# A change to a kernel

A Trainium2 kernel in raw Bass. Each change is traced through the code before it is run; then its result is given, and at the end why.

## The inputs

From the reference program:

~~~python
kernel_name = 'mk_xattn_ffn_d4_seqx_r4_7f59fb'
~~~

The reference program's inputs, by name, type and shape:

~~~text
x: float32 [4, 512, 512]
ctx_1024: float32 [4, 512, 256]
fside_BxSx2_0: float32 [4, 512, 2]
L0_xattn_in_proj_w: float32 [512, 256]
L0_xattn_conv_w: float32 [512, 4]
L0_xattn_conv_b: float32 [512]
L0_xattn_x_proj_w: float32 [48, 512]
L0_xattn_dt_proj_w: float32 [512, 16]
L0_xattn_dt_proj_b: float32 [512]
L0_xattn_A_log: float32 [512, 16]
L0_xattn_D: float32 [512]
L0_ffn_gate_W_packed: int32 [4096, 256]
L0_ffn_gate_scales: float32 [4096, 16]
L0_ffn_up_W_packed: int32 [4096, 256]
L0_ffn_up_scales: float32 [4096, 16]
L0_ffn_down_W_packed: int32 [512, 2048]
L0_ffn_down_scales: float32 [512, 128]
L1_xattn_Wq: float32 [512, 512]
L1_xattn_Wkv: float32 [256, 1024]
L1_xattn_Wout: float32 [512, 512]
L1_xattn_bout: float32 [512]
L1_ffn_w_gate: float32 [2048, 512]
L1_ffn_w_up: float32 [2048, 512]
L1_ffn_w_down: float32 [512, 2048]
L2_xattn_Wq: float32 [128, 256]
L2_xattn_bq: float32 [128]
L2_xattn_Wk: float32 [128, 256]
L2_xattn_bk: float32 [128]
L2_ffn_w1: float32 [2048, 512]
L2_ffn_g1: float32 [512]
L2_ffn_w2: float32 [2048, 512]
L2_ffn_g2: float32 [512]
L2_ffn_w3: float32 [512, 2048]
L2_ffn_g3: float32 [2048]
L3_xattn_in_proj_w: float32 [512, 256]
L3_xattn_conv_w: float32 [512, 1, 4]
L3_xattn_conv_b: float32 [512]
L3_xattn_x_proj_w: float32 [48, 512]
L3_xattn_dt_proj_w: float32 [512, 16]
L3_xattn_dt_proj_b: float32 [512]
L3_xattn_A_log: float32 [512, 16]
L3_xattn_D: float32 [512]
L3_ffn_W_gate: float32 [16, 512]
L3_ffn_W_qkv: float32 [1536, 512]
~~~

## The kernel

This version passes the check below. Parts that the changes do not touch are left out, as marked.

~~~python
from contextlib import ExitStack
import numpy as np
import concourse.bass as bass
from concourse import mybir
F32 = mybir.dt.float32
BF16 = mybir.dt.bfloat16
F16 = mybir.dt.float16
F32R = mybir.dt.float32r
I32 = mybir.dt.int32
ALU = mybir.AluOpType
ACT = mybir.ActivationFunctionType
AX = mybir.AxisListType
P = 128
B, L, D = 4, 512, 512
C = 256
NT = B * L // P
TB = L // P
KD = D // P
KC = C // P
BANK = 512
MAGIC = 1.5 * 2.0 ** 23
class Chain:
    def __init__(self, eng, sem):
        self.eng, self.sem, self.n, self.base = eng, sem, 0, 0
# ... lines 25 to 28 left out
    def settle(self):
        self.eng.wait_ge(self.sem, self.base + self.n)
# ... lines 31 to 33 left out
class Chip:
    def __init__(self, nc, ctx):
        self.nc, self.ctx, self.count = nc, ctx, 0
        self.X = self.sb("X", [P, NT, D])
        self.XN = self.sb("XN", [P, NT, D])
        self.ctxT = self.sb("ctxT", [P, KC, B * L])
        self.ident = self.sb("ident", [P, P])
        self.identb = self.sb("identb", [P, P], BF16)
        self.absmean = self.sb("absmean", [P, 6])
        self.loaded, self.stored = nc.alloc_semaphore("x_loaded"), nc.alloc_semaphore("output_stored")
        self.stores = 0
    def sb(self, name, shape, dt=F32, ctx=None):
        return (ctx or self.ctx).enter_context(self.nc.sbuf_tensor(name, shape, dt))
    def ps(self, name, shape, dt=F32, ctx=None):
        return (ctx or self.ctx).enter_context(self.nc.psum_tensor(name, shape, dt))
    def sem(self, name):
        return self.nc.alloc_semaphore(name)
# ... lines 51 to 54 left out
def stage_start(chip, x, ctx_dram):
    nc = chip.nc
    X, ctxT, ident = chip.X, chip.ctxT, chip.ident
    with ExitStack() as st:
# ... lines 59 to 61 left out
        s_one, s_id, s_idb = chip.sem("start_zero"), chip.sem("start_ident"), chip.sem("start_identb")
# ... lines 63 to 65 left out
        def _(sp):
            sp.dma_start(cn[:], ctx_dram.rearrange("b (t p) c -> p (b t) c", p=P)).then_inc(s_c, 16)
            sp.dma_start(X[:], x.rearrange("b (t p) c -> p (b t) c", p=P)).then_inc(chip.loaded, 16)
        @block.gpsimd
        def _(pool):
            pool.memset(ident[:], 0.0).then_inc(s_one, 1)
            pool.wait_ge(s_one, 1)
            pool.affine_select(out=ident[:], in_=ident[:], compare_op=ALU.not_equal, fill=1.0, base=0,
                               pattern=[[-1, P]], channel_multiplier=1).then_inc(s_id, 1)
# ... lines 75 to 98 left out
class Norm:
    def __init__(self, chip, name, st, eps=1e-5):
        self.chip, self.X, self.XN, self.eps = chip, chip.X, chip.XN, eps
        self.statistics = chip.sb(name + "_stats", [P, NT, 6], F32, st)
        self.mv = chip.sb(name + "_mv", [P, NT, 2], F32, st)
        self.std, self.rstd, self.shift = (chip.sb(f"{name}_{n}", [P, NT], F32, st) for n in ("std", "rstd", "shift"))
        self.epst = chip.sb(name + "_eps", [P, 1], F32, st)
        self.s_st, self.s_mv, self.s_eps, self.s_std, self.s_rs, self.s_sh, self.s_xa, self.s_xd = (
            chip.sem(f"{name}_{n}") for n in (
                "stats", "mv", "eps", "std", "rstd", "shift", "xn_act", "xn_dve"))
    def moments(self, dve):
        dve.memset(self.epst[:], self.eps).then_inc(self.s_eps, 1)
        dve.wait_ge(self.chip.loaded, 16)
        for t in range(NT):
            dve.bn_stats(self.statistics[:, t, :], self.X[:, t, :]).then_inc(self.s_st, 1)
        for t in range(NT):
            dve.wait_ge(self.s_st, t + 1)
# ... lines 116 to 151 left out
def stage_mamba(chip, name, bc_dram, in_w, conv_w, conv_b, x_w, dt_w, dt_b, a_log, d_skip):
    nc, X, XN, ctxT, ident = chip.nc, chip.X, chip.XN, chip.ctxT, chip.ident
    EB = in_w.shape[0] // P
    EH = EB // 2
    R = dt_w.shape[1]
# ... lines 157 to 160 left out
    with ExitStack() as st:
        def sb(n, shape, dt=F32):
            return chip.sb(f"{name}_{n}", shape, dt, st)
        def sem(n):
            return chip.sem(f"{name}_{n}")
# ... lines 166 to 172 left out
        NH, NA = 3, 3
        dB = [sb(f"dB{i}", [P, EH, L]) for i in range(2)]
        H = sb("H", [P, 2 * NH, L])
# ... lines 176 to 411 left out
        def _(pool):
            def add_error(b):
                pool.wait_ge(s_ln, b + 1)
                pool.wait_ge(s_err, b + 1)
                pool.tensor_tensor(delta[b % 2][:], delta[b % 2][:], du[b % 2][:], ALU.add).then_inc(s_log, 1)
# ... lines 417 to 437 left out
        def _(dve):
# ... lines 439 to 455 left out
            def softplus(b):
                dve.wait_ge(s_log, b + 1)
                dve.wait_ge(s_relu, (b + 1) * EB)
                dve.tensor_tensor(delta[b % 2][:], delta[b % 2][:], positive[:], ALU.add).then_inc(s_del, 1)
# ... lines 460 to 468 left out
            def add_y(b, t):
                dve.wait_ge(s_yt, b * TB + t + 1)
                at = X[:, b * TB + t, :]
                dve.tensor_tensor(at, at, bank("turn", b, t), ALU.add).then_inc(s_add, 1)
# ... lines 473 to 476 left out
            for b in range(B):
                for k in range(NU):
# ... lines 479 to 493 left out
                    dve.tensor_tensor_scan(ps_H[:], dA[:, 2 * n % NA, :], dB[n % 2][:, 0, :], 0.0,
                                           ALU.mult, ALU.add).then_inc(s_sc, 1)
# ... lines 496 to 498 left out
                    dve.tensor_tensor_scan(HP[n % NH], dA[:, (2 * n + 1) % NA, :], dB[n % 2][:, 1, :], 0.0,
                                           ALU.mult, ALU.add).then_inc(s_sc, 1)
# ... lines 501 to 508 left out
def transpose_norm(chip, name, xnT, preload=lambda sp: None):
    XN, ident = chip.XN, chip.ident
# ... lines 511 to 540 left out
def split_norm_transposed(chip, name, high, low, preload):
    XN, ident = chip.XN, chip.ident
# ... lines 543 to 579 left out
def stage_ffn4(chip, name, parked, ternary, gate_w, gate_s, up_w, up_s, down_w, down_s):
    nc, X, XN, ctxT, ident = chip.nc, chip.X, chip.XN, chip.ctxT, chip.ident
    F = gate_w.shape[0]
    G = F // 512
    R = 4
    NM = 3
# ... lines 586 to 588 left out
    with ExitStack() as st:
        def sb(n, shape, dt=F32):
            return chip.sb(f"{name}_{n}", shape, dt, st)
        def sem(n):
            return chip.sem(f"{name}_{n}")
# ... lines 594 to 597 left out
        s_V, s_park, s_back = sem("V"), sem("context_parked"), sem("context_back")
        def load(sp, g, first=False):
            for m, (w, s) in enumerate(((gate_w, gate_s), (up_w, up_s), (down_w, down_s))):
                at = bass.ds(g * 512, 512), bass.ds(g * 256, 256), bass.ds(g * NS, NS)
                src, ssrc = (w[at[0], :], s[at[0], :]) if m < 2 else (w[:, at[1]], s[:, at[2]])
                if not first:
                    sp.wait_ge(s_V, (g - 1) * 6 + 2 * m + 4)
                sp.dma_start(pk[m][:], src.rearrange("(r p) c -> p r c", p=P)).then_inc(s_pk[m], 16)
                sp.dma_start(sc[m][:], ssrc.rearrange("(r p) c -> p r c", p=P)).then_inc(s_pk[m], 16)
        def preload(sp):
            sp.dma_start(parked, ctxT[:]).then_inc(s_park, 16)
            load(sp, 0, first=True)
        split_norm_transposed(chip, name + "_xnT", xh, xl, preload)
        spare = ctxT[:].rearrange("p k (i c) -> p (k i) c", c=256)
# ... lines 612 to 619 left out
        V = [XN[:, m * R:(m + 1) * R, :] for m in range(NM)]
# ... lines 621 to 636 left out
        part, psum1, th = sb("part", [P, NT3, PIECES]), sb("part_sum", [P, NT3]), sb("threshold", [P, NT3, 2])
        ones = sb("ones", [P, P])
        s_one, s_aw, s_abs = sem("ones"), sem("absolute_loaded"), sem("absolute")
# ... lines 640 to 649 left out
        def _(sp):
# ... lines 651 to 661 left out
            sp.wait_ge(s_park, 16)
# ... lines 663 to 682 left out
            sp.dma_start(ctxT[:], parked).then_inc(s_back, 16)
            sp.wait_ge(s_back, 16)
        def dve_decode(dve, g, step, parked_wait=False):
            m, nib, op = step // 12, step // 6 % 2, step % 6
            unit, i = g * 6 + m * 2 + nib, nib
            if op == 0:
                dve.wait_ge(s_pk[m], 32 * (g + 1))
                dve.wait_ge(s_V, unit + 1)
                if parked_wait:
                    dve.wait_ge(s_park, 16)
# ... lines 693 to 699 left out
            elif op == 2:
                dve.wait_ge(s_code, 2 * unit + 2)
                dve.tensor_scalar(sgn[i], sign[i], -0.25, 1.0, ALU.mult, ALU.add).then_inc(s_sgn, 1)
            elif op == 3:
                dve.tensor_scalar(mag[i][:], code, 2.0, -8.0, ALU.mult, ALU.add).then_inc(s_mag, 1)
            elif op == 4:
                dve.wait_ge(s_mag, 3 * unit + 1)
                dve.scalar_tensor_tensor(out=mag[i][:], in0=code, scalar=-2.0, in1=mag[i][:],
                                         op0=ALU.add, op1=ALU.max).then_inc(s_mag, 1)
# ... lines 709 to 712 left out
        def normed_scales(dve, g, gb, m):
# ... lines 714 to 717 left out
            dve.tensor_reduce(power[:], expo[:].bitcast(F32), AX.X, ALU.max).then_inc(s_pow, 1)
# ... lines 719 to 721 left out
            dve.tensor_scalar(inv[:], power[:].bitcast(I32), -1.0, float((254 + W_UP) << 23), ALU.mult,
                              ALU.add).then_inc(s_pow, 1)
# ... lines 724 to 747 left out
        def _(pe):
# ... lines 749 to 773 left out
            def group(g, gb, prepare, first=False):
                for q in range(SLOTS):
# ... lines 776 to 787 left out
                    if 1 <= g <= NT3 and q == 2:
                        pe.wait_ge(s_one, 1)
# ... lines 790 to 812 left out
        def _(act):
            act.sem_inc(s_gel, 1)
            act.sem_inc(s_wt, 2)
            def group(g, gb, prepare, first=False):
                for q in range(SLOTS):
# ... lines 818 to 834 left out
                    if g < NT3:
                        act.wait_ge(s_aw, 16 * (n + 1))
                        act.activation(absolute, absolute, ACT.Abs, accum_out=part[:, g, q:q + 1]).then_inc(s_abs, 1)
# ... lines 838 to 874 left out
        def _(dve):
# ... lines 876 to 878 left out
            dve.memset(ones[:], 1.0).then_inc(s_one, 1)
            def fold(g, tc):
# ... lines 881 to 884 left out
                dve.tensor_tensor(x, x, ps_acc[:], ALU.add).then_inc(s_fold, 1)
            def thresholds(j):
# ... lines 887 to 891 left out
                dve.tensor_scalar(th[:, j, 0:1], mean, small, factor, ALU.add, ALU.mult).then_inc(s_thr, 1)
# ... lines 893 to 908 left out
            def group(g, gb, prepare, first=False):
                for q in range(SLOTS):
# ... lines 911 to 929 left out
                    if 1 <= g <= NT3 and q == 1:
                        dve.wait_ge(s_abs, PIECES * g)
                        dve.tensor_reduce(psum1[:, g - 1:g], part[:, g - 1, :], AX.X, ALU.add).then_inc(s_p1, 1)
# ... lines 933 to 957 left out
def stage_mix(chip, name, wq, bq, wk, bk):
    nc, X, XN, ctxT, ident = chip.nc, chip.X, chip.XN, chip.ctxT, chip.ident
    DH = wq.shape[0]
    with ExitStack() as st:
        def sb(n, shape, dt=F32):
            return chip.sb(f"{name}_{n}", shape, dt, st)
        def sem(n):
            return chip.sem(f"{name}_{n}")
        w_rows, wT, bias = sb("w_rows", [DH, 2, C]), sb("wT", [P, 2, KC, DH]), sb("bias", [DH, 2])
        qkT = sb("qkT", [DH, 2, L])
        rows = sb("rows", [P, TB, D])
# ... lines 969 to 977 left out
        s_rows, s_t, s_tc, s_o, s_f = (sem(n) for n in ("rows", "t", "t_copied", "out", "folded"))
# ... lines 979 to 985 left out
        def _(pool):
            norm.wait(pool)
            with pool.Fori(0, B) as b:
                pool.wait_ge(s_t, b * 8 + 1)
                pool.tensor_copy(rows[:], XN[:, bass.ds(b * TB, TB), :]).then_inc(s_rows, 1)
        @block.tensor
        def _(pe):
# ... lines 993 to 1006 left out
            with pe.Fori(0, B) as b:
# ... lines 1008 to 1018 left out
                for i in range(TB):
                    turn(b, i, rows)
# ... lines 1021 to 1051 left out
        def _(dve):
# ... lines 1053 to 1056 left out
            with dve.Fori(0, B) as b:
                for r in range(TB):
                    dve.wait_ge(s_e, b * TB + r + 1)
                    dve.tensor_reduce(top[:, r:r + 1], ps_e[:, r, :], AX.X, ALU.max, negate=True).then_inc(s_top, 1)
# ... lines 1061 to 1065 left out
                for l in range(TB):
                    dve.wait_ge(s_o, b * TB + l + 1)
                    x = X[:, bass.ds(b * TB + l, 1), :].rearrange("p o d -> p (o d)")
                    dve.tensor_tensor(x, x, ps_o[:, l % 2, :], ALU.add).then_inc(s_f, 1)
class Heads:
    def __init__(self, nc, name, hd, k_heads, chunks, causal):
        self.H, self.hd, self.KH, self.chunks, self.causal = 16, hd, k_heads, chunks, causal
        self.U = B * (D // hd) // self.H
        self.VH = k_heads
        self.scale = float(hd) ** -0.5
        self.ROWS = len(chunks[0]) * hd
        assert self.ROWS + 2 <= P
        self.q = nc.dram_tensor(name + "_q_parts", (self.U, 3, self.H * hd, L), BF16).ap()
# ... lines 1079 to 1085 stand in the diff
    VP = -(-V // 32) * 32
    G = P // VP
    HH = H // 2
    NB = 3
    UB = U // B
    dst = X if add else XN
    with ExitStack() as st:
        def sb(n, shape, dt=F32):
            return chip.sb(f"{name}_{n}", shape, dt, st)
# ... lines 1095 to 1103 stand in the diff
        mrow = [sb(f"max_rows{i}", [2 * HH, L], BF16) for i in range(2)]
        yT = sb("yT", [P, L])
        inv, y = sb("inv", [P, TB, G]), sb("y", [P, TB, G, hd])
        maskA = sb("mask_q", [P, P], BF16)
        NR = 3
        ps_a = chip.ps(name + "_a", [P, NR, 512], F32, st)
        ps_s = chip.ps(name + "_s", [P, NR, 512], F32, st)
        ps_v, ps_y = chip.ps(name + "_pv", [P, L], F32, st), chip.ps(name + "_turned", [P, TB, P], F32, st)
        heads_y = ps_y[:].rearrange("p q (g v) -> p q g v", g=G)
# ... lines 1113 to 1119 stand in the diff
        s_yc, s_yt = sem("y_copied"), sem("y_turned")
        s_mh, s_mt, s_mc, s_ms, s_ml = (sem(n) for n in ("m_parts", "m_turned", "m_copied", "m_stored", "m_loaded"))
        s_sp, s_cut = sem("m_high"), sem("cut")
        block = st.enter_context(nc.Block())
        UG = H // G
        def begins(u, g):
# ... lines 1126 to 1134 left out
            for g in range(g0 + 1, g1):
                for p in range(2):
                    group(g, p)
            group(g1, 0)
            group(g1, 1, last=True)
        def pairs(u, g, p):
# ... lines 1141 to 1193 stand in the diff
                        for j in range(2):
                            at = prob[p][e][:, j, (2 * p + j) * P:(2 * p + j + 1) * P]
                            m = pool.affine_select(out=at, in_=at, compare_op=ALU.is_ge, fill=0.0, base=0,
                                                   pattern=[[1, P]], channel_multiplier=-1)
                        m.then_inc(s_cut, 1)
                for u in range(U):
# ... lines 1200 to 1203 left out
        def _(pe):
            def logits(out, lhs, rhs, cols, mask, diag, rows0):
                for c in range(NCH):
                    k = rows0 if c == 0 else ROWS
                    pe_last = pe.matmul(out[:, cols], lhs(c, k), rhs(c, k), start=(c == 0),
                                        stop=(c == NCH - 1 and mask is None))
# ... lines 1210 to 1213 left out
            def A(u, g, half, e, j):
                i, h = u % NB, g * G + e
                kh = h if KH > 1 else 0
                if turned[0]:
                    pe.wait_ge(s_mc, turned[0])
                if half == 0 and e == 0:
                    pe.wait_ge(s_in[i], 16 * NIN * (u // NB + 1))
                qt = 2 * half + j
                n = (qt + 1) * P if hs.causal else L
                at = tile(u, g, half, e, j)
                pe.wait_ge(s_red, at + 1)
                logits(ps_a[:, at % NR, :],
                       lambda c, k: qS[i][c][0:k, h, qt * P:(qt + 1) * P],
                       lambda c, k: kS[i][c][0:k, kh, 0:n],
                       slice(0, n), maskA if hs.causal else None, slice(qt * P, (qt + 1) * P), ROWS).then_inc(s_a, 1)
            def QK(u, g, pair, e, j):
                i, h = u % NB, g * G + e
                kh = h if KH > 1 else 0
# ... lines 1232 to 1234 left out
                q0 = kt * P if hs.causal else 0
                logits(ps_s[:, at % NR, :],
                       lambda c, k: kS[i][c][0:k, kh, kt * P:(kt + 1) * P],
                       lambda c, k: qS[i][c][0:k, h, q0:L],
                       slice(q0, L), None, None, R0).then_inc(s_qk, 1)
            def PV(u, g, pair, j):
                i = u % NB
                if hs.causal:
                    pe.wait_ge(s_cut, (pairs(u, g, pair) + 1) * G)
                else:
                    pe.wait_ge(s_exp, tile(u, g, pair, G - 1, 1) + NR + 1)
                kt = 2 * pair + j
                q0 = kt * P if hs.causal else 0
                for e in range(G):
                    c = (g * G + e) * V if KH > 1 else 0
                    m = pe.matmul(ps_v[e * VP:(e + 1) * VP, q0:], vS[i][:, kt, c:c + VP], prob[pair][e][:, j, q0:],
# ... lines 1251 to 1287 left out
            def turn_max(n, reduced):
                pe.wait_ge(s_mh, n + 1)
                pe.wait_ge(s_red, reduced)
# ... lines 1291 to 1295 left out
            if hs.causal:
                pe.wait_ge(s_mask, 2)
            for u in range(-1, U):
                if u == 0:
                    pe.wait_ge(s_one, 2 * NB)
# ... lines 1301 to 1313 left out
        def _(act):
            def exp(u, g, pair, e, j):
                at = tile(u, g, pair, e, j)
                act.wait_ge(s_qk, at + 1)
                act.wait_ge(s_pv, pairs(u, g, pair) + 1)
                q0 = (2 * pair + j) * P if hs.causal else 0
                act.activation(prob[pair][e][:, j, q0:], ps_s[:, at % NR, q0:], ACT.Exp, scale=hs.scale).then_inc(s_exp, 1)
# ... lines 1321 to 1335 left out
            act.sem_inc(s_exp, NR)
            if parked:
                act.wait_ge(parked, 16)
# ... lines 1339 to 1350 left out
        def _(dve):
            dve.sem_inc(s_red, NR)
            dve.sem_inc(s_norm, 1)
            def red(u, g, half, e):
                h = g * G + e
                for j in range(2):
# ... lines 1357 to 1360 left out
                    dve.tensor_reduce(mx[u % 2][:, qt, h:h + 1], ps_a[:, at % NR, 0:n], AX.X, ALU.max,
                                      negate=True).then_inc(s_red, 1)
            def norm(u, ug):
                g = u * UG + ug
                dve.wait_ge(s_yt, g + 2)
                dve.reciprocal(inv[:], heads_y[:, :, :, hd]).then_inc(s_inv, 1)
                dve.wait_ge(s_inv, (2 if add else 1) * g + 1)
# ... lines 1368 to 1370 left out
                if add:
                    dve.tensor_tensor(y[:], heads_y[:, :, :, 0:hd], f, ALU.mult).then_inc(s_inv, 1)
                    dve.wait_ge(s_inv, 2 * g + 2)
                    dve.tensor_tensor(out, out, y[:], ALU.add).then_inc(s_norm, 1)
                else:
                    dve.tensor_tensor(out, heads_y[:, :, :, 0:hd], f, ALU.mult).then_inc(s_norm, 1)
# ... lines 1377 to 1385 left out
            def split_max(n):
                u, hh = n // 2, n % 2
                m = mx[u % 2][:, :, hh * HH:(hh + 1) * HH]
                dve.wait_ge(s_red, TB * HH * (n + 1) + NR)
# ... lines 1390 to 1400 left out
def rope_tables(chip, name, pos, freq, cosT, sinT, preload):
# ... lines 1402 to 1405 left out
    with ExitStack() as st:
        def sb(n, shape, dt=F32):
            return chip.sb(f"{name}_{n}", shape, dt, st)
        def sem(n):
            return chip.sem(f"{name}_{n}")
# ... lines 1411 to 1434 left out
        def _(act):
# ... lines 1436 to 1439 left out
            for i, out in enumerate((sinT, cosT)):
# ... lines 1441 to 1443 left out
        def _(dve):
# ... lines 1445 to 1447 left out
            for i in range(2):
# ... lines 1449 to 1452 left out
                ch.step(dve.tensor_scalar(ang[:], ps[:], i * PI / 2, None, ALU.add))
                ch.step(dve.tensor_scalar(turns[:], ang[:], 1 / (2 * PI), MAGIC, ALU.mult, ALU.add))
                ch.step(dve.tensor_scalar(turns[:], turns[:], -MAGIC, None, ALU.add))
                ch.step(dve.scalar_tensor_tensor(out=ang[:], in0=turns[:], scalar=-C1, in1=ang[:],
                                                 op0=ALU.mult, op1=ALU.add))
                ch.step(dve.scalar_tensor_tensor(out=ang[:], in0=turns[:], scalar=-C2, in1=ang[:],
                                                 op0=ALU.mult, op1=ALU.add))
                dve.tensor_scalar(ang[:], ang[:], 3.1415925, -3.1415925, ALU.min, ALU.max).then_inc(s_r, 1)
def stage_attention(chip, name, hs, pos, freq, wq, wkv, wout, bout):
    nc, X, XN, ctxT, ident = chip.nc, chip.X, chip.XN, chip.ctxT, chip.ident
    V = hs.hd + 1
    NH = D // hs.hd
    x_dram = nc.dram_tensor(name + "_x", (P, NT, D), F32).ap()
    s_park, s_back = chip.sem(name + "_x_parked"), chip.sem(name + "_x_back")
    def restore_x(sp):
# ... lines 1468 to 1473 stand in the diff
        def sem(n):
            return chip.sem(f"{name}_{n}")
        W, wv, s_w = {"q": sb("wq", [P, KD, D]), "k": sb("wk", [P, KC, D])}, sb("wv", [P, KC, D]), sem("w")
        cosT, sinT = sb("cos", [P, B, L]), sb("sin", [P, B, L])
        def load_weights(sp):
            sp.dma_start(x_dram, X[:]).then_inc(s_park, 16)
# ... lines 1480 to 1489 left out
        parts = [sb(f"parts{i}", [P, 3, L], BF16) for i in range(2)]
        vrow = [sb(f"vrow{i}", [P, NH, V]) for i in range(2)]
# ... lines 1492 to 1496 left out
        s_st = [sem(f"stored{i}") for i in range(2)]
        s_one, s_pv, s_vc = sem("ones"), sem("v"), sem("v_copied")
        s_vs = [sem(f"v_stored{i}") for i in range(2)]
# ... lines 1500 to 1502 left out
        def _(sp):
            UB = hs.U // B
            for n, (w, b, g) in enumerate(ITEMS):
                sp.wait_ge(s_p3, n + 1)
                u, r = b * UB + g * UB // KD, g % (KD // UB) * P
                sp.dma_start((hs.q if w == "q" else hs.k)[u, :, r:r + P, :].rearrange("a p t -> p a t"),
                             parts[n % 2][:]).then_inc(s_st[n % 2], 16)
                if n % 2:
                    t = n // 2
                    sp.wait_ge(s_vc, t + 1)
                    for h in range(UB):
# ... lines 1514 to 1519 stand in the diff
        @block.tensor
        def _(pe):
            pe.wait_ge(s_w, 48)
            pe.wait_ge(s_sw, 2)
            def rotated(n):
                pe.wait_ge(s_raw, n + 1)
# ... lines 1526 to 1528 left out
            for n, (w, b, g) in enumerate(ITEMS):
# ... lines 1530 to 1548 left out
        def _(dve):
# ... lines 1550 to 1552 left out
            def last_part(n):
                dve.wait_ge(s_p2, n + 1)
                dve.tensor_tensor(parts[n % 2][:, 2, :], ra[n % 2][:], parts[n % 2][:, 1, :],
                                  ALU.subtract).then_inc(s_p3, 1)
            for n, (w, b, g) in enumerate(ITEMS):
# ... lines 1558 to 1569 left out
        def _(pool):
            for i in range(2):
                pool.memset(vrow[i][:, :, hs.hd:V], 1.0).then_inc(s_one, 1)
            for n in range(len(ITEMS)):
# ... lines 1574 to 1576 left out
                pool.tensor_tensor(rb[i][:], ra[i][:], rb[i][:], ALU.add).then_inc(s_ro, 1)
                pool.wait_ge(s_p1, n + 1)
                pool.tensor_tensor(ra[i][:], rb[i][:], parts[i][:, 0, :], ALU.subtract).then_inc(s_r1, 1)
        @block.scalar
        def _(act):
            act.wait_ge(s_one, 2)
# ... lines 1583 to 1589 left out
            for n in range(len(ITEMS)):
# ... lines 1591 to 1594 left out
                if n >= 2:
                    act.wait_ge(s_st[i], 16 * (n // 2))
                act.copy(parts[i][:, 0, :], rb[i][:]).then_inc(s_p1, 1)
                act.wait_ge(s_r1, n + 1)
                act.copy(parts[i][:, 1, :], ra[i][:]).then_inc(s_p2, 1)
                if n % 2:
                    t = n // 2
                    act.wait_ge(s_pv, t + 1)
                    if t >= 2:
# ... lines 1604 to 1610 stand in the diff
    with ExitStack() as st:
        aT = chip.sb(name + "_aT", [P, KD, B * L], F32, st)
        w, bias = chip.sb(name + "_w", [P, KD, D], F32, st), chip.sb(name + "_bias", [P, D], F32, st)
        s_w = chip.sem(name + "_w")
        def load_weights(sp):
            sp.dma_start(w[:], wout.rearrange("(k p) n -> p k n", p=P)).then_inc(s_w, 16)
            sp.dma_start(bias[:], bout.rearrange("(o n) -> o n", o=1).broadcast_to([P, D])).then_inc(s_w, 16)
# ... lines 1618 to 1632 left out
        def _(pool):
            pool.wait_ge(s_w, 32)
            pool.wait_ge(s_back, 16 * B)
            for t in range(NT):
                pool.tensor_tensor(X[:, t, :], X[:, t, :], bias[:], ALU.add).then_inc(s_b, 1)
        @block.vector
        def _(dve):
            for t in range(NT):
                dve.wait_ge(s_b, t + 1)
                dve.wait_ge(s_o, t + 1)
                dve.tensor_tensor(X[:, t, :], X[:, t, :], ps[:, t % 4, :], ALU.add).then_inc(s_f, 1)
def stage_routed_attention(chip, name, hs, w_gate, w_qkv, out):
# ... lines 1645 to 1650 stand in the diff
        def sem(n):
            return chip.sem(f"{name}_{n}")
        wT, gT = sb("wT", [P, KD, 3 * D]), sb("gT", [P, KD, NH])
        with ExitStack() as s2:
            norm = Norm(chip, name + "_norm", s2)
            wr = chip.sb(name + "_w_rows", [P, 3 * KD, D], F32, s2)
# ... lines 1657 to 1698 left out
        sel = [sb(f"sel{i}", [P, 2, NH, hd]) for i in range(2)]
        kv = [sb(f"kv{i}", [P, 2, V]) for i in range(2)]
        rest = [sb(f"rest{i}", [P, L]) for i in range(2)]
        parts = [sb(f"parts{i}", [P, 3, L], BF16) for i in range(2)]
        ps_q, ps_kv = chip.ps(name + "_pq", [P, 2, 512], F32, st), chip.ps(name + "_pkv", [P, 2, 2, 512], F32, st)
        ps_g, ps_k = chip.ps(name + "_pg", [P, NT, NH], F32, st), chip.ps(name + "_pk", [hd, 512], F32, st)
# ... lines 1705 to 1709 left out
        s_st, s_vs = ([sem(f"{n}{i}") for i in range(2)] for n in ("stored", "v_stored"))
# ... lines 1711 to 1713 left out
        def _(pe):
# ... lines 1715 to 1723 left out
            for b in range(B):
                for g in range(KD + 1):
# ... lines 1726 to 1748 left out
                    else:
                        turn = b * TB + TB - 1
                        pe.wait_ge(s_kvr, turn + 1)
                        pe.transpose(ps_k[:, (TB - 1) * P:], kv[turn % 2][:, 0, 0:hd], ident[:]).then_inc(s_kt, 1)
        @block.gpsimd
        def _(pool):
            pool.iota(rank[:, 0, :], [[-1, NH]], base=NH, channel_multiplier=0,
                      allow_small_or_imprecise_dtypes=True).then_inc(s_rank, 1)
            for i in range(2):
                pool.memset(kv[i][:, 1, hd:V], 1.0).then_inc(s_rank, 1)
        @block.vector
        def _(dve):
# ... lines 1761 to 1779 left out
            def select(t):
# ... lines 1781 to 1784 left out
                for j, p in enumerate((pick, pickv)):
                    w = p[:, t, :].rearrange("p (h o) -> p h o", o=1).broadcast_to([P, NH, hd])
# ... lines 1787 to 1789 left out
                if t >= 2:
                    dve.wait_ge(s_kt, t - 1)
                    dve.wait_ge(s_vs[i], 16 * (t // 2))
                dve.tensor_reduce(kv[i][:, :, 0:hd], sel[i][:].rearrange("p j h d -> p j d h"), AX.X,
                                  ALU.add).then_inc(s_kvr, 1)
            def split(n):
                i, (b, g) = n % 2, ITEMS[n]
                src, rows = (ps_q[:, i, :], P) if g < KD else (ps_k[:], hd)
# ... lines 1798 to 1800 left out
                dve.tensor_tensor(rest[i][0:rows], src, parts[i][0:rows, 0, :], ALU.subtract).then_inc(s_r1, 1)
                dve.wait_ge(s_p2, n + 1)
                dve.tensor_tensor(parts[i][0:rows, 2, :], rest[i][0:rows], parts[i][0:rows, 1, :],
                                  ALU.subtract).then_inc(s_p3, 1)
            for n, (b, g) in enumerate(ITEMS):
# ... lines 1806 to 1809 left out
        def _(act):
# ... lines 1811 to 1815 left out
            for n, (b, g) in enumerate(ITEMS):
                i = n % 2
                if g < KD:
                    src, rows = ps_q[:, i, :], P
                    act.wait_ge(s_p, b * KD + g + 1)
                else:
                    src, rows = ps_k[:], hd
                    act.wait_ge(s_kt, (b + 1) * TB)
                if n >= 2:
                    act.wait_ge(s_st[i], 16 * (n // 2))
                act.copy(parts[i][0:rows, 0, :], src).then_inc(s_p1, 1)
                act.wait_ge(s_r1, n + 1)
                act.copy(parts[i][0:rows, 1, :], rest[i][0:rows]).then_inc(s_p2, 1)
        @block.sync
        def _(sp):
            for n, (b, g) in enumerate(ITEMS):
                i = n % 2
                if g < KD:
                    t = b * TB + g
                    sp.wait_ge(s_kvr, t + 1)
                    sp.dma_start(hs.v[b, :, g, :], kv[t % 2][:, 1, :]).then_inc(s_vs[t % 2], 16)
                    dst, rows = hs.q[b, :, g * P:(g + 1) * P, :], P
                else:
# ... lines 1839 to 1848 stand in the diff
        self.rows = chip.sb(name + "_rows", [1, 2, D], F32, st)
        self.first = chip.sb(name + "_first", [P, D], F32, st)
        self.one = chip.sb(name + "_one", [1, P], F32, st)
        self.spread = chip.ps(name + "_spread", [P, 2, D], F32, st)
        self.s_rows, self.s_one, self.s_spread, self.s_first = (
            chip.sem(f"{name}_{n}") for n in ("rows", "one", "spread", "first"))
    def load(self, sp):
        for j in range(2):
            sp.dma_start(self.rows[:, j, :], self.gains[j].rearrange("(o n) -> o n", o=1)).then_inc(self.s_rows, 16)
        sp.dma_start(self.first[:], self.gains[0].rearrange("(o n) -> o n", o=1).broadcast_to([P, D])
                     ).then_inc(self.s_first, 16)
    def broadcast(self, pe):
        pe.wait_ge(self.s_rows, 32)
        pe.wait_ge(self.s_one, 1)
        for j in range(2):
            m = pe.matmul(self.spread[:, j, :], self.one[:], self.rows[:, j, :], start=True, stop=True)
        m.then_inc(self.s_spread, 1)
def ternary_weights(chip, name, mats, first, wT, wscale, gained, peak, squares):
    nc = chip.nc
    with ExitStack() as st:
        def sb(n, shape, dt=F32):
            return chip.sb(f"{name}_{n}", shape, dt, st)
        def sem(n):
            return chip.sem(f"{name}_{n}")
# ... lines 1873 to 1884 left out
        mean = chip.absmean[:, first:first + 3]
        block = st.enter_context(nc.Block())
        @block.sync
        def _(sp):
            for n in range(12):
# ... lines 1890 to 1898 left out
                if n == 1 and gained:
                    gained.load(sp)
# ... lines 1901 to 1917 left out
        def _(act):
# ... lines 1919 to 1939 left out
            if gained:
                norm.wait(act)
                for t in range(NT):
                    if t:
                        act.wait_ge(s_sq, t)
                    act.activation(junk[:], chip.XN[:, t, :], ACT.Square, accum_out=squares[:, t:t + 1]).then_inc(s_sq, 1)
        @block.gpsimd
        def _(pool):
            if gained:
                pool.memset(gained.one[:], 1.0).then_inc(gained.s_one, 1)
                pool.wait_ge(gained.s_first, 16)
                norm.wait(pool)
                for t in range(NT):
                    if t >= 2:
                        pool.wait_ge(s_peak, 2 * (t - 2) + 1)
                    pool.tensor_tensor(xg[0][t % 2][:], chip.XN[:, t, :], gained.first[:], ALU.mult).then_inc(s_xg, 1)
        @block.vector
        def _(dve):
# ... lines 1958 to 1972 left out
            def peak_of(j, t, x):
                dve.tensor_reduce(peak[:, j, t:t + 1], x, AX.X, ALU.max, apply_absolute_value=True).then_inc(s_peak, 1)
            if gained:
                dve.wait_ge(gained.s_spread, 1)
                for t in range(NT):
                    if t >= 2:
                        dve.wait_ge(s_peak, 2 * (t - 1))
                    dve.tensor_tensor(xg[1][t % 2][:], chip.XN[:, t, :], gained.spread[:, 1, :], ALU.mult).then_inc(s_xd, 1)
# ... lines 1981 to 1992 left out
def quantised_input(chip, name, gained, wscale, m, squares, xqT, gsc):
    nc, XN = chip.nc, chip.XN
    NX = len(xqT)
    RING = 3
    with ExitStack() as st:
        def sb(n, shape, dt=F32):
            return chip.sb(f"{name}_{n}", shape, dt, st)
        def sem(n):
            return chip.sem(f"{name}_{n}")
# ... lines 2002 to 2029 left out
        def rounded(eng, n):
# ... lines 2031 to 2033 left out
            eng.tensor_scalar(xq[n % RING][:], r1[n % RING][:], MAGIC, -MAGIC, ALU.add, ALU.add).then_inc(s_xq, 1)
# ... lines 2035 to 2040 left out
        def _(dve):
# ... lines 2042 to 2060 left out
            for n in range(NT * NX):
# ... lines 2062 to 2067 left out
                else:
                    dve.tensor_scalar(r1[i][:], XN[:, t, :], q[:, j, t:t + 1], None, ALU.mult).then_inc(s_r, 1)
                    rounded(dve, n)
def stage_bitffn(chip, name, mats, first, gains=None):
    nc, X, XN = chip.nc, chip.X, chip.XN
# ... lines 2073 to 2076 left out
    with ExitStack() as st0:
# ... lines 2078 to 2087 left out
        st = st0.enter_context(ExitStack())
        def sb(n, shape, dt=F32):
            return chip.sb(f"{name}_{n}", shape, dt, st)
        def sem(n):
            return chip.sem(f"{name}_{n}")
# ... lines 2093 to 2119 left out
        def _(pe):
            pe.sem_inc(s_ht, 2)
            pe.sem_inc(s_d, 2)
            def gate_up(t):
                for c in range(NC):
                    n = t * NC + c
                    pe.wait_ge(s_sig, n + 1)
                    for m, (bank, sem_, j) in enumerate(((ps_g, s_g, 0), (ps_u, s_u, NX - 1))):
# ... lines 2128 to 2215 left out
        def _(dve):
# ... lines 2217 to 2236 left out
            def quantise(t, p, part):
# ... lines 2238 to 2263 left out
                else:
                    ch.settle()
                    dve.wait_ge(s_ht, t + 1)
                    dve.tensor_scalar(hq[p][:], r1, -MAGIC, 127.0, ALU.add, ALU.min).then_inc(s_q, 1)
            def fold(t, p):
                dve.wait_ge(s_d, t + 3)
                x = X[:, bass.ds(t, 1), :].rearrange("p o d -> p (o d)")
                dve.scalar_tensor_tensor(out=x, in0=ps_d[:], scalar=dsc[p][:], in1=x,
                                         op0=ALU.mult, op1=ALU.add).then_inc(s_f, 1)
# ... lines 2273 to 2301 left out
def build(nc, a, out):
    with ExitStack() as ctx:
        chip = Chip(nc, ctx)
# ... lines 2305 to 2308 left out
        parked = nc.dram_tensor("ctx_parked", (P, KC, B * L), F32).ap()
# ... lines 2310 to 2390 left out
~~~

## The check

Each version is built for the chip and then run in the instruction-level simulator with its race detector on. The run must end, and the outputs must be finite and agree with the reference within bounds. A version can fail by a data race, a semaphore race, a deadlock, NaN or inf, wrong values, a read of memory that it has not written, or a refusal by the build. The simulator fills memory that was never written with NaN and refuses most reads of bytes that still belong to an earlier tile.

## Change 1, to the kernel above

~~~diff
--- before.py
+++ after.py
@@ -1079,7 +1079,32 @@
         self.k = nc.dram_tensor(name + "_k_parts", (self.U, 3, self.KH * hd, L), BF16).ap()
         self.v = nc.dram_tensor(name + "_v", (self.U, P, TB, self.VH * (hd + 1)), F32).ap()
         self.m = nc.dram_tensor(name + "_max", (self.U, 2, 2, self.H // 2, L), BF16).ap()
-def attention_core(chip, name, hs, add, spare, out=None, parked=None, restore=None):
+class UnitBuffers:
+    def __init__(self, chip, name, hs, st):
+        self.hs = hs
+        V = hs.hd + 1
+        VP = -(-V // 32) * 32
+        rows = [hs.ROWS + 2] + [hs.ROWS] * (len(hs.chunks) - 1)
+        self.q = [chip.sb(f"{name}_q_{c}", [r, hs.H, L], BF16, st) for c, r in enumerate(rows)]
+        self.k = [chip.sb(f"{name}_k_{c}", [r, hs.KH, L], BF16, st) for c, r in enumerate(rows)]
+        self.v = chip.sb(name + "_v", [P, TB, hs.KH * V + VP - V], F32, st)
+        self.s_in = chip.sem(name + "_stack")
+        self.parts = sum(len(c) for c in hs.chunks) + 1
+        self.loads = 2 * self.parts - 1
+    def load(self, sp, u, part=None):
+        hs, n = self.hs, 0
+        for c, pairs in enumerate(hs.chunks):
+            for j, (qp, kp) in enumerate(pairs):
+                rows = slice(j * hs.hd, (j + 1) * hs.hd)
+                if part in (None, n):
+                    sp.dma_start(self.q[c][rows], hs.q[u, qp].rearrange("(h d) t -> d h t", d=hs.hd)
+                                 ).then_inc(self.s_in, 16)
+                    sp.dma_start(self.k[c][rows], hs.k[u, kp].rearrange("(h d) t -> d h t", d=hs.hd)
+                                 ).then_inc(self.s_in, 16)
+                n += 1
+        if part in (None, n):
+            sp.dma_start(self.v[:, :, 0:hs.KH * (hs.hd + 1)], hs.v[u]).then_inc(self.s_in, 16)
+def attention_core(chip, name, hs, first, add, spare, out=None, parked=None, restore=None):
     nc, X, XN, ident, identb = chip.nc, chip.X, chip.XN, chip.ident, chip.identb
     U, H, hd, KH, NCH, ROWS = hs.U, hs.H, hs.hd, hs.KH, len(hs.chunks), hs.ROWS
     V = hd + 1
@@ -1095,9 +1120,8 @@
         def sem(n):
             return chip.sem(f"{name}_{n}")
         R0 = ROWS + 2
-        qS = [[sb(f"q{i}_{c}", [R0 if c == 0 else ROWS, H, L], BF16) for c in range(NCH)] for i in range(NB)]
-        kS = [[sb(f"k{i}_{c}", [R0 if c == 0 else ROWS, KH, L], BF16) for c in range(NCH)] for i in range(NB)]
-        vS = [sb(f"v{i}", [P, TB, KH * V + VP - V]) for i in range(NB)]
+        buffers = [first] + [UnitBuffers(chip, f"{name}_{i}", hs, st) for i in range(1, NB)]
+        qS, kS, vS = [x.q for x in buffers], [x.k for x in buffers], [x.v for x in buffers]
         prob = [[spare[:, (p * G + e) * 2:(p * G + e) * 2 + 2, :] for e in range(G)] for p in range(2)]
         mx = [sb(f"minus_max{i}", [P, TB, H]) for i in range(2)]
         mh = [sb(f"max_parts{i}", [P, TB, 2, HH], BF16) for i in range(2)]
@@ -1113,7 +1137,7 @@
         def ps_m(n):
             bank = ps_a[0:2 * HH, (TB * HH * (n + 1) + (2 * G if n + 1 < 2 * U else 0)) % NR, 0:TB * P // 2]
             return bank.bitcast(BF16).rearrange("p (q t) -> p q t", q=TB)
-        s_in = [sem(f"stack{i}") for i in range(NB)]
+        s_in = [x.s_in for x in buffers]
         s_one, s_mask = sem("ones"), sem("mask")
         s_a, s_red, s_qk, s_exp, s_pv, s_norm, s_inv = (sem(n) for n in (
             "a", "reduced", "qk", "exp", "pv", "normalised", "inverse"))
@@ -1141,53 +1165,46 @@
             return (u * UG + g) * 2 + p
         def tile(u, g, p, e, j):
             return (pairs(u, g, p) * G + e) * 2 + j
-        NIN = 2 * sum(len(c) for c in hs.chunks) + 1
+        NIN = first.loads
         @block.sync
         def _(sp):
             def load(u):
-                i = u % NB
                 if u >= NB:
                     sp.wait_ge(s_pv, 2 * UG * (u - NB + 1) + 2)
-                for c, pairs in enumerate(hs.chunks):
-                    for j, (qp, kp) in enumerate(pairs):
-                        rows = slice(j * hd, (j + 1) * hd)
-                        sp.dma_start(qS[i][c][rows], hs.q[u, qp].rearrange("(h d) t -> d h t", d=hd)
-                                     ).then_inc(s_in[i], 16)
-                        sp.dma_start(kS[i][c][rows], hs.k[u, kp].rearrange("(h d) t -> d h t", d=hd)
-                                     ).then_inc(s_in[i], 16)
-                sp.dma_start(vS[i][:, :, 0:KH * V], hs.v[u]).then_inc(s_in[i], 16)
+                buffers[u % NB].load(sp, u)
             def max_rows(u, hh):
                 n = 2 * u + hh
                 sp.wait_ge(s_mc, n + 1)
                 sp.dma_start(hs.m[u, hh].rearrange("a h t -> (a h) t"), mrow[hh][:]).then_inc(s_ms, 16)
                 sp.wait_ge(s_ms, 16 * (n + 1))
                 sp.dma_start(qS[u % NB][0][ROWS:R0, hh * HH:(hh + 1) * HH, :], hs.m[u, hh]).then_inc(s_ml, 16)
-            for u in range(NB):
-                load(u)
+            sp.wait_ge(s_red, NR + H // 2)
+            load(1)
             for u in range(U):
                 max_rows(u, 0)
                 max_rows(u, 1)
                 if out is not None and u % UB == 0 and u:
                     sp.wait_ge(s_norm, u * UG + 1)
                     store_batch(chip, sp, out, u // UB - 1)
-                if u + NB - 1 < U and u >= 1:
+                if u + NB - 1 < U:
                     load(u + NB - 1)
             if restore is not None:
                 sp.wait_ge(s_pv, 2 * UG * U + 2)
                 restore(sp)
         @block.gpsimd
         def _(pool):
+            if hs.causal:
+                pool.memset(maskA[:], 0.0).then_inc(s_mask, 1)
+                pool.wait_ge(s_mask, 1)
+                pool.affine_select(out=maskA[:], in_=maskA[:], compare_op=ALU.is_ge, fill=-1e30, base=0,
+                                   pattern=[[-1, P]], channel_multiplier=1).then_inc(s_mask, 1)
             for i in range(NB):
-                pool.memset(kS[i][0][ROWS:R0], 1.0).then_inc(s_one, 1)
+                pool.memset(kS[i][0][hs.ROWS:R0], 1.0).then_inc(s_one, 1)
                 pool.wait_ge(s_one, 2 * i + 1)
                 pool.memset(vS[i][:, :, KH * V:], 1.0).then_inc(s_one, 1)
                 pool.wait_ge(s_one, 2 * i + 2)
             pool.wait_ge(s_one, 2 * NB)
             if hs.causal:
-                pool.memset(maskA[:], 0.0).then_inc(s_mask, 1)
-                pool.wait_ge(s_mask, 1)
-                pool.affine_select(out=maskA[:], in_=maskA[:], compare_op=ALU.is_ge, fill=-1e30, base=0,
-                                   pattern=[[-1, P]], channel_multiplier=1).then_inc(s_mask, 1)
                 def cut(u, g, p):
                     for e in range(G):
                         pool.wait_ge(s_exp, tile(u, g, p, e, 1) + NR + 1)
@@ -1468,6 +1485,8 @@
         for b in range(B):
             at = slice(b * TB, (b + 1) * TB)
             sp.dma_start(X[:, at, :], x_dram[:, at, :]).then_inc(s_back, 16)
+    outer = ExitStack()
+    first = UnitBuffers(chip, name + "_core_0", hs, outer)
     with ExitStack() as st:
         def sb(n, shape, dt=F32, c=st):
             return chip.sb(f"{name}_{n}", shape, dt, c)
@@ -1514,6 +1533,12 @@
                         sp.dma_start(hs.v[t // TB * UB + h, :, t % TB, :],
                                      vrow[t % 2][:, h * hs.H:(h + 1) * hs.H, :].rearrange("p h d -> p (h d)")
                                      ).then_inc(s_vs[t % 2], 16)
+                if n == 2 * KD + 2:
+                    for i in range(2):
+                        sp.wait_ge(s_st[i], 16 * KD)
+                        sp.wait_ge(s_vs[i], 16 * UB * TB // 2)
+                if n % 2 == 0 and 0 <= n // 2 - KD - 1 < first.parts:
+                    first.load(sp, 0, n // 2 - KD - 1)
             for i in range(2):
                 sp.wait_ge(s_st[i], 16 * len(ITEMS) // 2)
                 sp.wait_ge(s_vs[i], 16 * UB * NT // 2)
@@ -1604,7 +1629,8 @@
                         act.wait_ge(s_vs[t % 2], 16 * (hs.U // B) * (t // 2))
                     act.copy(vrow[t % 2][:, :, 0:hs.hd],
                              ps_v[:, t % 2, :].rearrange("p (h d) -> p h d", d=hs.hd)).then_inc(s_vc, 1)
-    attention_core(chip, name + "_core", hs, add=False, spare=X, parked=s_park, restore=restore_x)
+    attention_core(chip, name + "_core", hs, first, add=False, spare=X, parked=s_park, restore=restore_x)
+    outer.close()
     out_projection(chip, name + "_out", wout, bout, s_back)
 def out_projection(chip, name, wout, bout, s_back):
     nc, X = chip.nc, chip.X
@@ -1645,6 +1671,8 @@
     nc, X, XN, ident = chip.nc, chip.X, chip.XN, chip.ident
     NH, hd = w_gate.shape[0], hs.hd
     V = hd + 1
+    outer = ExitStack()
+    first = UnitBuffers(chip, name + "_core_0", hs, outer)
     with ExitStack() as st:
         def sb(n, shape, dt=F32):
             return chip.sb(f"{name}_{n}", shape, dt, st)
@@ -1839,10 +1867,18 @@
                     dst, rows = hs.k[b], hd
                 sp.wait_ge(s_p3, n + 1)
                 sp.dma_start(dst.rearrange("a p t -> p a t"), parts[i][0:rows]).then_inc(s_st[i], 16)
+                if n == KD + 2:
+                    sp.wait_ge(s_st[0], 16 * (KD // 2 + 1))
+                    sp.wait_ge(s_st[1], 16 * (KD // 2))
+                    for i in range(2):
+                        sp.wait_ge(s_vs[i], 16 * TB // 2)
+                if 0 <= n - KD - 2 < first.parts:
+                    first.load(sp, 0, n - KD - 2)
             for i in range(2):
                 sp.wait_ge(s_st[i], 16 * len(ITEMS) // 2)
                 sp.wait_ge(s_vs[i], 16 * NT // 2)
-    attention_core(chip, name + "_core", hs, add=True, spare=XN, out=out)
+    attention_core(chip, name + "_core", hs, first, add=True, spare=XN, out=out)
+    outer.close()
 class Gains:
     def __init__(self, chip, name, st, gains):
         self.gains = gains[0:2]
~~~

### Trace

1. Hunks in order.
- `UnitBuffers`: holds q, k, v tiles and `s_in`; `parts = sum+1`, `loads = 2*parts-1`; `load` issues all parts or one.
- `attention_core` allocation: buffer 0 is `first`; buffers 1 and 2 are local.
- `s_in` comes from the buffers.
- Core sync queue: `NIN = first.loads`; `load(0)` is gone; `load(1)` follows `s_red >= NR + H//2`; `load(u+2)` now also runs at u=0. Pool: the mask moves ahead of the ones.
- `stage_attention`: `first` is allocated on `outer`, live through the projection stage.
- Its sync loop: waits on `s_st`, `s_vs` at `n == 2*KD+2`, then `first.load` parts.
- `outer.close()` after the core.
- `stage_routed_attention`: the same allocation.
- Its sync loop: waits at `n == KD+2`, then parts; `outer.close()`.

2. Load counts. With S = sum of pairs, old NIN = 2S+1 and new `2*(S+1)-1` = 2S+1. Parts 0..S-1 issue two DMAs, part S issues v, so the total is NIN if all parts fit in the loops. PE waits `16 * NIN * (u // NB + 1)`. Unit 1 loads before the loop, unit 2 at u=0, unit u+2 at u. Each unit below U loads once. `s_in[0]` is raised in the earlier block and awaited in the core, like `chip.loaded`. Counts agree.

3. Can `sp.wait_ge(s_red, NR + H // 2)` hang? The value is 3+8 = 11. `dve.sem_inc(s_red, NR)` gives 3, and 8 reductions follow from A on unit 0, which needs only buffer 0. `split_max(0)` needs `TB*HH*1+NR` = 35, later. `turned[0]` is zero until the first turn. The PE order is left out. PE's `s_one` wait at u==0 depends on Pool's own instructions only. No cycle in the printed lines. `s_red` has one incrementing engine, whose `sem_inc` comes before all its reductions, so here the value 11 is unambiguous.

4. Core `load(2)` at u=0 follows `max_rows(0,1)`. 2 < NB, so no `s_pv` wait applies; buffer 2 has no earlier user. Pool memsets touch rows `ROWS:R0` and columns `KH*V:`, disjoint from the DMA rows `0:ROWS` and columns `0:KH*V`. The mask still raises `s_mask` to 2 before `pe.wait_ge(s_mask, 2)`. Closed.

5. Routed stage, q and k. `for g in range(KD + 1)` gives five items per batch, n = 5b+g. Unit 0 is batch 0 (`hs.q[b, ...]`), n = 0..4. `i = n % 2`: `s_st[0]` gets n=0,2,4, which is 48 = `16*(KD//2+1)`; `s_st[1]` gets n=1,3, which is 32 = `16*(KD//2)`. The amounts match. At n=6, stores 5 and 6 are already issued. Could they fill the count? The Trainium skill, "DMA: Bandwidth & Descriptors", warns that two DMAs in flight on one semaphore can meet a wait early. Store 6 follows `sp.wait_ge(s_p3, 7)`; that increment follows `dve.wait_ge(s_p2, n+1)`, from ACT after `act.wait_ge(s_st[i], 16 * (n // 2))` = 48 on `s_st[0]`. So 48 was reached before store 6. Store 5 likewise follows ACT's `s_st[1] >= 32`. Both waits are ordered.

6. Routed stage, v. Batch 0 stores t=0..3, two per semaphore, 32 = `16*TB//2`. Before the wait at n=6, t=4 (n=5) and t=5 (n=6) are issued. Each follows `sp.wait_ge(s_kvr, t+1)`, and `select(t)` has `dve.wait_ge(s_vs[i], 16 * (t // 2))` = 32 for t=4 and 5 before the reduce that raises `s_kvr`. The line setting `i` in `select` is left out. The value 32 is reached before the later stores issue. Parts run at n=6..5+parts, within 20 items for parts up to 14.

7. Rope stage, q and k. The end wait `16 * len(ITEMS) // 2` and `16*UB*NT//2` give t up to 15, so 32 items, with t = n//2. The ITEMS list is left out; TB tokens tiles per batch at every second item fits 8 items per batch, q and k with KD groups each. Batch 0 is n=0..7: four stores per semaphore, 64 = `16*KD`. The wait sits at n=10, after stores 8, 9, 10. Store 8 follows ACT's `s_st[0] >= 64`; store 9 follows `s_st[1] >= 64`; store 10 follows `s_st[0] >= 80`. All later increments come after 64.

8. Rope stage, v. Each t issues UB DMAs on `s_vs[t%2]`. Batch 0 is t=0..3: 2*UB DMAs per semaphore, `16*UB*TB//2` = 32*UB. By n=10, t=4 (n=9) is issued on `s_vs[0]`. It follows `sp.wait_ge(s_vc, 5)`, raised by the copy after `act.wait_ge(s_vs[t % 2], 16 * (hs.U // B) * (t // 2))` = 32*UB. On `s_vs[1]` only t=1,3 exist, so 32*UB is their full count. Unit 0 reads `hs.v[0]`, written at t=0..3, h=0. Closed by those two lines.

9. Rope parts schedule. Part `n//2 - 5` runs at even n: n=10 gives 0, n=30 gives 10. The wait at n=10 precedes part 0 on the same queue. Up to 11 parts fit. `ROWS = len(chunks[0])*hd` with `ROWS+2 <= P`; the chunk lists are left out. Three bf16 parts per operand give at most nine pairs, so ten parts. All fit. The loads may still be in flight when the stage's SBUF is freed, but they write only `first`, and read DRAM that nobody rewrites.

10. Space. In the core the total is unchanged. In the projection stages `first` is added. Per partition, `Chip` holds X 32768, XN 32768, ctxT 16384, ident 512, identb 256, absmean 24: about 81 KiB. One buffer costs NCH*16*512*2 = 16 KiB*NCH for q, the same for k when KH=16 (1 KiB*NCH when KH=1), plus v. The passing core holds three buffers beside 81 KiB, so one buffer is below about 45 KiB. Rope stage: wq 8, wk 4, wv 4, cos 8, sin 8, parts 6, vrow about 4 KiB, about 42 KiB printed. Routed stage: wT 24 KiB, wr 24 KiB, rest 4, parts 6. Further tiles are left out, so the totals cannot be formed. The printed parts give about 170 KiB at worst for the rope stage, below the roughly 208 KiB usable. A transposed input of 32 KiB would bring it close. This stays open as a possibility only.

11. Freed order. `outer` opens before the stage's `st` and closes after the core's `st`, so allocation stays nested. The names `name_core_0_q_c` and `name_core_1_q_c` are distinct. The core's pool memsets on buffer 0 touch rows and columns that the early loads do not write. `max_rows` writes `qS[0][0][ROWS:R0]`, also disjoint. Every byte PE reads from buffer 0 is behind `s_in[0]`, `s_one` or the max-row load, as before.

12. Weighing. No printed line shows a fault. The riskiest new access is `first.load` reading `hs.q[0]`, `hs.k[0]`, `hs.v[0]` while later stores share the semaphores; `sp.wait_ge(s_st[i], 16 * KD)` and its routed twin close it, with the ACT and DVE waits ordering the later increments. The remaining risk is an SBUF refusal in a projection stage, then a semaphore race from an order not printed. The forecast is a pass.

Verdict before the run: it passes the check (chance of passing: 66 in 100).

### Result

The version failed with a data race.

~~~text
RaceCondition: Serialization hazard (Pool instruction with Q7 core 6 writing SBUF partitions 96-111 then Pool instruction with Q7 core 0 writing SBUF partitions 96-111): the earlier instruction is Pool instruction #834 and engine Pool is only synchronized with Pool instructions through #833 when the current instruction issues; two Q7 cores both reading, or both writing, the same 16 SBUF partitions at the same time can corrupt data and hang the Pool engine (seen on trn2 hardware). Make the Pool engine wait for the earlier instruction's completion before it issues the current one.
Earlier instruction:
I-33451 :  PL TensorScalarAffineSelect out=[dt.bfloat16@f3_core_mask_q_set:[[128, 128], [1, 128]]] in=[R[Pool_val_-246811958_33452], dt.bfloat16@f3_core_mask_q_set:[[128, 128], [1, 128]]] base=0 pattern=[[-1, 128]] channel_multiplier=1 compare_op=AluOpType.is_ge fill_value=nan  update:S[f3_core_mask]++1
Current instruction:
I-33454 :  PL Memset out=[dt.bfloat16@f3_core_0_k_0_set+49152:[[512, 2], [1, 512]]] mode=Const constant=16256  update:S[f3_core_ones]++1
~~~

## Trying a fix

The message names two writing Pool instructions. The earlier, #834, is the `affine_select` on `maskA`: 128 partitions from 0, so Q7 core 6 writes 96-111. The current one is the `memset` of `kS[0][0][hs.ROWS:R0]`: offset 49152 / 512 is partition 96, and cores count from there, so core 0 writes 96-97. Pool is synchronized only through #833, the mask `memset`, which `pool.wait_ge(s_mask, 1)` covers. Change 1 moved the mask block directly ahead of the ones loop, and nothing on Pool waits for the second `s_mask` increment; PE's wait does not hold Pool. Step 4 checked bytes, not cores. Formerly the mask followed `pool.wait_ge(s_one, 2 * NB)`. A Pool wait for 2 directly after the `affine_select` keeps the early mask. The ones loop already waits after each `memset`.

~~~diff
--- before.py
+++ after.py
@@ -1199,4 +1199,5 @@
                 pool.affine_select(out=maskA[:], in_=maskA[:], compare_op=ALU.is_ge, fill=-1e30, base=0,
                                    pattern=[[-1, P]], channel_multiplier=1).then_inc(s_mask, 1)
+                pool.wait_ge(s_mask, 2)
             for i in range(NB):
                 pool.memset(kS[i][0][hs.ROWS:R0], 1.0).then_inc(s_one, 1)
~~~

The two mask instructions raise `s_mask` to exactly 2, so the new wait cannot hang, and core 6 has finished with partitions 96-111 before core 0 writes there. The wait stands inside `if hs.causal`, so a core without the mask is untouched. No space or count changes. The remaining risk is a fault hidden behind this one, in the early loads of buffer 0 or in the routed stage, which the run may not have reached. A pass is expected. Chance of passing: 85 in 100.

The patched version passed the check.

The run confirms that the wait removes the reported hazard and that no other fault shows in the check; the patched version was not run on a chip. The patch cures the fault: Pool now waits for the select itself before the first ones `memset`. It gives up only the overlap of those two instructions and keeps the rest of the change.

## Why change 1 failed

The rule comes from the message and concerns partitions, not tensors, so disjoint bytes do not help. Before the change, `cut` waited on `s_exp` before the next Pool write. The Trainium skill, "GPSIMD Engine Reference", agrees that consecutive Pool instructions are no barrier between cores. On trn2 such an overlap has been seen to corrupt data and hang the engine; whether these two meet depends on timing.

The trace in hindsight. Step 4's "Closed." is false. Its sentence on `s_mask` and `pe.wait_ge(s_mask, 2)` holds, but does not settle the order on Pool. The step checked the mask's PE consumer and compared the memsets with the DMA rows, but never looked at the moved block's new neighbour on Pool.

The printed code pointed at it. Every memset in the ones loop is followed by a wait (`pool.wait_ge(s_one, 2 * i + 1)`, `2 * i + 2`), although `kS` and `vS` share no bytes. After the move, select then memset was the one pair among the core's printed Pool writes before `cut` with no wait between, and the memset starts at partition `ROWS`, not 0.

Step 12's "No printed line shows a fault" is therefore false. The semaphore counts of steps 2 and 5 to 8 recount correctly. The trace named no second fault; the space risk of step 10 did not occur, since the patched version keeps those allocations.

To carry over. When a block of Pool instructions is moved, check its instructions against the Pool instructions that now stand before and after it with no wait between: if two different Q7 cores both read or both write the same 16 partitions, as here from different start partitions, Pool must wait for the earlier instruction's completion, even for different tensors. Waits between unrelated Pool writes in the passing code can be a sign of this rule.
